# A change to a kernel

A Trainium2 kernel in raw Bass for eight cores. Each change is traced through the code before it is run; then its result is given, and at the end why.

## The inputs

The reference program's inputs, by name, type and shape, before any split over the cores:

~~~text
x: float32 [128, 32, 512]
itok_B_0_15: int32 [128]
itok_B_3_7: int32 [128]
itok_B_2_6: int32 [128]
itok_B_0_7: int32 [128]
itok_B_2182_4065: int32 [128]
_lenS: int32 [128]
L0_cond_weights: float32 [16, 32, 32]
L1_cond_A: float32 [8, 512, 16]
L1_cond_B: float32 [8, 16, 512]
L2_cond_W_gate: float32 [1376, 512]
L2_cond_W_up: float32 [1376, 512]
L2_cond_W_down: float32 [512, 1376]
L2_cond_A_gate: float32 [1, 16, 16, 512]
L2_cond_B_gate: float32 [1, 16, 1376, 16]
L2_cond_A_up: float32 [1, 16, 16, 512]
L2_cond_B_up: float32 [1, 16, 1376, 16]
L2_cond_A_down: float32 [1, 16, 16, 1376]
L2_cond_B_down: float32 [1, 16, 512, 16]
L3_cond_W_sess: float32 [8, 32, 64]
L3_cond_b_sess: float32 [8, 64]
L3_cond_W2: float32 [64, 32]
L3_cond_b2: float32 [32]
~~~

## The kernel

This version passes the check below. Parts that the changes do not touch are left out, as marked.

~~~python
import numpy as np
import concourse.bass as bass
import concourse.mybir as mybir
F32, R32, I32 = mybir.dt.float32, mybir.dt.float32r, mybir.dt.int32
ALU, ACT = mybir.AluOpType, mybir.ActivationFunctionType
CORES = 8
BATCH, CH, T = 128, 32, 512
P = 128
NB = BATCH // CORES
NT = NB * CH
G = NT // P
GB = P // CH
Q = 2
QB = NB // Q
QT = NT // Q
KH = T // P
F = 1376
FC = -(-F // P)
RK = 16
NA0, NA1, NA2, NS = 16, 8, 16, 8
HID, SRC = 64, 32
SIDE = P // 2
SCALE2 = 0.5
EARLY = 4
B0 = EARLY * 2 * P
B1 = 2 * F - B0 + T
DEFER = 5
NOW = FC - DEFER
PARTS = [(g, 0, T) for g in range(G - 1)] + [(G - 1, 0, T // 2), (G - 1, T // 2, T // 2)]
LATE = len(PARTS) - 1
DVE_LOW = (2, LATE)
WRAW, WRING, BRING, DRAW, DRING, ARING = 3, 2, 3, 3, 5, 6
WARM = 7
ADRAW = 3
AW = 32
AS = NB * RK // AW
AU = (FC + 1) // 2
AD_FROM, AD_OVER = 2, 2
RANK_LAG = 3
B3_AT = 3
I_C0, I_C3, I_C2, I_C1, I_LEN, I_SEQ, I_S, I_P0, I_P3, I_P2, I_PD, I_CD = 0, 4, 12, 14, 30, 38, 42, 43, 44, 45, 46, 47
I_CA, I_PA = I_CD + AS, I_CD + AS + G
NI = I_PA + G
K_ID, K_CH, K_AD = 0, P, P + 1
NK = P + 2
def width(c):
    return min(P, F - c * P)
def build_program():
    from contextlib import ExitStack
    nc = bass.Bass("TRN2", target_bir_lowering=False)
    def given(name, shape, dt=F32):
        return nc.dram_tensor(name, shape, dt, kind="ExternalInput").ap()
    x = given("x", [NT, T])
    ids = given("ids", [P, NI], I32)
    consts = given("consts", [P, NK])
    mask8_t = given("mask8_t", [P, QT])
    w0t = given("w0t", [NA0 * CH * GB, P])
    b1t = given("b1t", [P, KH * P])
    a1t = given("a1t", [P, T])
    agu_t = given("agu_t", [2 * NA2 * RK, T])
    ad_t = given("ad_t", [NA2 * RK * GB, FC * AW])
    bt0_t = given("bt0_t", [NA2 * RK, B0])
    bt1_t = given("bt1_t", [NA2 * RK, B1])
# ... lines 64 to 69 left out
    out = nc.dram_tensor("out", [NT, T], F32, kind="ExternalOutput").ap()
    ctx = ExitStack()
    with ctx:
        def sb(name, shape, dt):
            return ctx.enter_context(nc.sbuf_tensor(name, shape, dt))
        def sem(name):
            return ctx.enter_context(nc.semaphore(name))
        def sems(name, n):
            return [sem(f"{name}{i}") for i in range(n)]
        def f(ap):
            return ap.bitcast(F32)
        def at(place):
            here = [place]
            def alloc(name, shape, dt):
                n = 4
                for s in shape[1:]:
                    n *= s
                t = nc.alloc_sbuf_tensor_at(name, shape, dt, offset=here[0])
                here[0] += -(-n // 32) * 32
                return t
            return alloc
        kc = sb("kc", [P, NK], F32)
        mask8 = sb("mask8", [P, QT], F32)
        lead = sb("lead", [P, 1], F32)
        identr = sb("identr", [P, P], R32)
        idt = sb("idt", [P, NI], I32)
        idx0, idx3, idx2 = sb("idx0", [P, G], I32), sb("idx3", [P, 2 * G], I32), sb("idx2", [P, Q], I32)
        idxa, idxd = sb("idxa", [P, G], I32), sb("idxd", [P, AS], I32)
        chosen1 = sb("chosen1", [P, NB], F32)
        live = sb("live", [P, 2 * G], F32)
        seqf = sb("seqf", [P, G], F32)
        steps = sb("steps", [P, T], F32)
        b3raw, b3col = sb("b3raw", [NB, P], F32), sb("b3col", [P, 2 * G], F32)
        b2col = sb("b2col", [P, 1], F32)
        w2raw, w2h, w2l = sb("w2raw", [P, 3 * HID], F32), sb("w2h", [P, 3 * HID], R32), sb("w2l", [P, 3 * HID], R32)
        ident = kc[:, K_ID:K_ID + P]
        at_x = nc.sbuf_base
        xth, xtl = sb("xth", [P, KH, NT], R32), sb("xtl", [P, KH, NT], R32)
        place = at(at_x)
# ... lines 109 to 121 left out
        place = at(at_bt0)
# ... lines 123 to 126 left out
        b1raw, b1h, b1l = sb("b1raw", [P, KH * P], F32), sb("b1h", [P, KH * P], R32), sb("b1l", [P, KH * P], R32)
        a1raw, a1h, a1l = sb("a1raw", [P, T], F32), sb("a1h", [P, T], R32), sb("a1l", [P, T], R32)
        place = at(at_l1)
        w3raw, bdl = place("w3raw", [P, 2 * G, P], F32), place("bdl", [P, G, T], R32)
        at_w0 = nc.sbuf_base
        bdh = sb("bdh", [P, G, T], R32)
        place = at(at_w0)
        w0raw, w0i = place("w0raw", [P, G, P], F32), place("w0i", [P, G, P], F32)
        at_bt1 = nc.sbuf_base
        btraw1 = sb("btraw1", [P, Q, B1], F32)
        agt = at(at_bt1)("agt", [P, G, KH * P], F32)
        at_act = nc.sbuf_base
        actr = sb("actr", [P, ARING, 2, NT], R32)
        acth, actl = actr[:, :, 0, :], actr[:, :, 1, :]
        xraw = at(at_act)("xraw", [P, G, T], F32)
        place = at(at_act)
        x2full = place("x2full", [P, KH, NT], F32)
        tgm = place("tgm", [P, 2, NT], F32)
        adraw = at(at_act + ADRAW * 2 * NT * 4)("adraw", [P, AS, FC * AW], F32)
        assert AS * FC * AW <= (ARING - ADRAW) * 2 * NT
        at_wd = nc.sbuf_base
        wdh, wdl = sb("wdh", [P, DRING, T], R32), sb("wdl", [P, DRING, T], R32)
        aguraw = at(at_wd)("aguraw", [P, G, T], F32)
        at_wgu = nc.sbuf_base
        wgraw = sb("wgraw", [P, WRAW, 2 * KH * P], F32)
        wgh, wgl = sb("wgh", [P, WRING, 2 * KH * P], R32), sb("wgl", [P, WRING, 2 * KH * P], R32)
        bth, btl = sb("bth", [P, BRING, Q, 2 * P], R32), sb("btl", [P, BRING, Q, 2 * P], R32)
        place = at(at_wgu)
# ... lines 155 to 158 left out
        xp = ctx.enter_context(nc.psum_tensor("xp", [P, G, T], F32))
        turn = [ctx.enter_context(nc.psum_tensor(f"turn{i}", [P, 512], F32)) for i in range(3)]
        rank = ctx.enter_context(nc.psum_tensor("rank", [P, 512], F32))
        def x3_sums(n):
            g, a, w = PARTS[n]
            return xp[:, 0, 0:w] if n == LATE else xp[:, g, a:a + w]
        def x3_kept(n):
            return x3f[:, n, :] if n < G - 1 else x3_sums(n)
        def steps_of(n):
            _, a, w = PARTS[n]
            return slice(a, a + w)
        def hidden(n, h):
            if n < G - 1:
                return [[turn[0], turn[1]], [turn[2], rank]][n % 2][h][:]
            w = PARTS[n][2]
            return (rank if n == LATE else turn[2])[:, h * w:(h + 1) * w]
        def mlp_out(n):
            if n < G - 1:
                return hidden(n, 0)
            w = PARTS[n][2]
            return turn[2][:, 0:w] if n == LATE else xp[:, 1, 0:w]
        def second_low(n):
            return (s_gl_dve, DVE_LOW.index(n) + 1) if n in DVE_LOW else (s_gl[1], n + 1 - len([i for i in DVE_LOW if i < n]))
        def before(n):
            return min(n - 2, 1)
        d_ids, d_consts, d_small, d_mask = sem("d_ids"), sem("d_consts"), sem("d_small"), sem("d_mask")
        d_x, d_w0 = sems("d_x", G), sems("d_w0", G)
        d_b1, d_a1 = sem("d_b1"), sem("d_a1")
        d_agu = sems("d_agu", G)
        d_ad, d_bt0, d_bt1, d_w3, d_b3 = (sem(f"d_{n}") for n in ("ad", "bt0", "bt1", "w3", "b3"))
        d_wgu, d_wd = sems("d_wgu", WRAW), sems("d_wd", DRAW)
        d_out = sems("d_out", 2)
        s_warm, s_idx, s_cols, s_steps, s_identr = sem("s_warm"), sem("s_idx"), sem("s_cols"), sem("s_steps"), sem("s_identr")
        s_w0i, s_zero, s_x2f = sem("s_w0i"), sem("s_zero"), sem("s_x2f")
        s_l1wh, s_b1l, s_a1l = sem("s_l1wh"), sem("s_b1l"), sem("s_a1l")
        s_l0, s_x1h, s_x1l, s_x2h, s_x2l = (sem(f"s_{n}") for n in ("l0", "x1h", "x1l", "x2h", "x2l"))
        s_l1a, s_l1b = sem("s_l1a"), sem("s_l1b")
        s_t1m, s_t1h, s_t1l = sem("s_t1m"), sem("s_t1h"), sem("s_t1l")
        s_agut, s_agt = sem("s_agut"), sem("s_agt")
# ... lines 198 to 211 left out
        TURNS = ([("agu", 0), ("t1", 1), ("agu", 1), ("agu", 2), ("agu", 3)]
                 + [(n, c) for c in range(B3_AT + 1) for n in ("gate", "up")]
                 + [("b3", 0)] + [(n, c) for c in range(B3_AT + 1, FC) for n in ("gate", "up")])
        def bank(what):
            return turn[TURNS.index(what) % 3]
        def bank_free(eng, what):
            i = TURNS.index(what)
            if i < 3:
                return
            n, u = TURNS[i - 3]
            eng.wait_ge({"t1": s_t1m, "agu": s_agt, "b3": s_b3c, "gate": s_sil, "up": s_mul}[n], u + 1)
        def side(odd):
            return slice(odd * SIDE, (odd + 1) * SIDE)
        def tokens(ap, odd):
            return ap.rearrange("p (q o n) -> p q o n", o=2, n=P)[:, :, odd, :]
        def half(ap, q):
            return ap[:, :, q * QT:(q + 1) * QT]
        def xp_half(q):
            return xp[:, 2 * q:2 * q + 2, :].rearrange("p b (k n) -> p (b k) n", k=2)
        def t1_bank(q):
            return bank(("t1", q)) if q else rank
        def cols(q):
            return slice(q * QT, (q + 1) * QT)
        def wgu_cols(c):
            return slice(2 * KH * P * c, 2 * KH * P * c + 2 * KH * width(c))
        def raw_b(c):
            m = 2 * width(c)
            return btraw0[:, :, 2 * P * c:2 * P * c + m] if c < EARLY else btraw1[:, :, 2 * P * c - B0:2 * P * c - B0 + m]
        def ad_chunks(u):
            return 2 * u, min(FC, 2 * u + 2)
        def ad_at(c):
            turn_of = c - AD_FROM
            return range(AU * turn_of // AD_OVER, AU * (turn_of + 1) // AD_OVER) if 0 <= turn_of < AD_OVER else range(0)
        def ad_piece(ap, u):
            a, z = ad_chunks(u)
            return ap[:, a:z, :]
        def b_arrived(eng, c):
            eng.wait_ge(*((d_bt0, 16 * Q) if c < EARLY else (d_bt1, 16 * Q)))
        block = ctx.enter_context(nc.Block())
        @block.sync
        def _(sp):
            sp.dma_start(idt[:], ids).then_inc(d_ids, 16)
            def load_x(g):
                sp.dma_start(xraw[:, g, :], x[g * P:(g + 1) * P, :]).then_inc(d_x[g], 16)
            sp.dma_start(kc[:], consts).then_inc(d_consts, 16)
            load_x(0)
            load_x(1)
            sp.dma_start(b1raw[:], b1t).then_inc(d_b1, 16)
            sp.wait_ge(d_x[0], 16)
            load_x(2)
            sp.wait_ge(d_w0[0], 16)
            load_x(3)
            def load_wgu(c):
                if c >= WRAW:
                    sp.wait_ge(s_wgl, c - WRAW + 1)
                sp.dma_start(wgraw[:, c % WRAW, 0:2 * KH * width(c)], wgu_t[:, wgu_cols(c)]).then_inc(d_wgu[c % WRAW], 16)
            def load_wd(c):
                if c >= DRAW:
                    sp.wait_ge(s_wdl, c - DRAW + 1)
                sp.dma_start(wdraw[0:width(c), c % DRAW, :], wd_t[c * P:c * P + width(c), :]).then_inc(d_wd[c % DRAW], 16)
            sp.wait_ge(d_w0[1], 16)
            sp.dma_start(a1raw[:], a1t).then_inc(d_a1, 16)
            sp.wait_ge(d_agu[1], 16)
            load_wgu(0)
            sp.dma_start(mask8[:], mask8_t).then_inc(d_mask, 16)
            sp.wait_ge(d_bt0, 16 * Q)
            load_wgu(1)
            load_wd(0)
            for dst, src in ((w2raw, w2t), (b2col, b2t)):
                sp.dma_start(dst[:], src).then_inc(d_small, 16)
            for c in range(1, FC):
                if c + 1 < FC:
                    load_wgu(c + 1)
                load_wd(c)
            for n, (g, _, _) in enumerate(PARTS):
                sp.wait_ge(*((s_f2, n + 1) if n < G - 1 else (s_f2_last, n - G + 2)))
                sp.dma_start(out[g * P:(g + 1) * P, steps_of(n)], fo[:, g % 2, steps_of(n)]).then_inc(d_out[g % 2], 16)
            for i, done in enumerate(d_out):
                sp.wait_ge(done, 16 * len([g for g, _, _ in PARTS if g % 2 == i]))
        @block.gpsimd
        def _(pool):
            def gather(dst, table, idx, col, done, rows=P):
                nc.gpsimd.indirect_dma_start(
                    dst, None, table, bass.IndirectOffsetOnAxis(idx[0:rows, col:col + 1], 0)).then_inc(done, 16)
            nc.gpsimd.iota(steps[:], pattern=[[1, T]], base=0, channel_multiplier=0,
                           allow_small_or_imprecise_dtypes=True).then_inc(s_steps, 1)
            pool.wait_ge(s_idx, 1)
            for g in range(G):
                gather(w0raw[:, g, :], w0t, idx0, g, d_w0[g])
            pool.wait_ge(s_idx, 5)
            for g in range(G):
                gather(aguraw[:, g, :], agu_t, idxa, g, d_agu[g])
            def low(dst, src, high, s):
                nc.gpsimd.tensor_tensor(dst, src, f(high), ALU.subtract).then_inc(s, 1)
            def b_low(c):
                pool.wait_ge(s_bth, c + 1)
                m = 2 * width(c)
                low(btl[:, c % BRING, :, 0:m], raw_b(c), bth[:, c % BRING, :, 0:m], s_btl)
            def act_low(c):
                pool.wait_ge(s_acth, c + 1)
                m = width(c)
                low(actl[0:m, c % ARING, :], actf[0:m, c % 2, :], acth[0:m, c % ARING, :], s_actl)
            for q in range(Q):
                gather(btraw0[:, q, :], bt0_t, idx2, q, d_bt0)
            def ad_gathers(a, z):
                for b in range(a, z):
                    gather(adraw[:, b, :], ad_t, idxd, b, d_ad)
            pool.wait_ge(s_l1b, Q)
            ad_gathers(0, 2)
            b_low(0)
# ... lines 322 to 340 left out
            def gelu_low(n):
                g, t = PARTS[n][0], steps_of(n)
                pool.wait_ge(s_gh[1], n + 1)
                if n >= 2:
                    pool.wait_ge(s_o, before(n) + 1)
                low(gl[:, g % 2, 1, t], graw[:, g % 2, 1, t], gh[:, g % 2, 1, t], second_low(n)[0])
            def residual(n):
                pool.wait_ge(s_f1, n + 1)
                nc.gpsimd.tensor_tensor(fo[:, n % 2, :], x3_kept(n), fo[:, n % 2, :], ALU.add).then_inc(s_f2, 1)
# ... lines 350 to 356 left out
        def _(act):
            def copy(dst, src, s):
                nc.scalar.activation(dst, src, ACT.Copy).then_inc(s, 1)
            def w_high(c):
                act.wait_ge(d_wgu[c % WRAW], 16 * (c // WRAW + 1))
                if c >= WRING:
                    act.wait_ge(s_up, c - WRING + 1)
                m = 2 * KH * width(c)
                copy(wgh[:, c % WRING, 0:m], wgraw[:, c % WRAW, 0:m], s_wgh)
            def b_high(c):
                b_arrived(act, c)
                if c >= BRING:
                    act.wait_ge(s_up, c - BRING + 1)
                m = 2 * width(c)
                copy(bth[:, c % BRING, :, 0:m], raw_b(c), s_bth)
# ... lines 372 to 378 left out
            def silu(c):
                act.wait_ge(s_gate, c + 1)
                if c >= 2:
                    act.wait_ge(s_mul, c - 1)
                nc.scalar.activation(sil[0:width(c), c % 2, :], bank(("gate", c))[0:width(c), :], ACT.Silu).then_inc(s_sil, 1)
# ... lines 384 to 390 left out
            def x1_high(q):
                act.wait_ge(s_l0, 2 * q + 2)
                copy(half(xth, q), xp_half(q), s_x1h)
            def t1_high(q):
                act.wait_ge(s_t1m, q + 1)
                copy(t1h[:, cols(q)], tm[:, cols(q)], s_t1h)
            def x2_high(q):
                act.wait_ge(s_l1b, q + 1)
                copy(half(xth, q), xp_half(q), s_x2h)
            def x2_full(q):
                act.wait_ge(s_l1b, q + 1)
                copy(half(x2full, q), xp_half(q), s_x2f)
            def agu_copy(g):
                act.wait_ge(s_agut, g + 1)
                copy(agt[:, g, :], bank(("agu", g))[:], s_agt)
            def ad_high(u):
                if u == 0:
                    act.wait_ge(s_adt, AS)
                copy(ad_piece(adh, u), ad_piece(adt, u), s_adh)
            def tg_high(w):
                act.wait_ge(s_tgm, 2 * (w + 1))
                copy(tgu_h[:, w, :], tgm[:, w, :], s_tgh)
            act.wait_ge(s_warm, 1)
            nc.scalar.activation(lead[:], tm[:, 0:1], ACT.Copy)
            act.wait_ge(d_b1, 16)
            copy(b1h[:], b1raw[:], s_l1wh)
            act.wait_ge(d_consts, 16)
            copy(identr[:], ident, s_identr)
            x1_high(0)
            x1_high(1)
            act.wait_ge(d_a1, 16)
            copy(a1h[:], a1raw[:], s_l1wh)
            t1_high(0)
            agu_copy(0)
# ... lines 425 to 505 left out
        def _(dve):
            def low(dst, src, high, s):
                nc.vector.tensor_tensor(dst, src, f(high), ALU.subtract).then_inc(s, 1)
            def w_low(c):
                dve.wait_ge(s_wgh, c + 1)
                m = 2 * KH * width(c)
                low(wgl[:, c % WRING, 0:m], wgraw[:, c % WRAW, 0:m], wgh[:, c % WRING, 0:m], s_wgl)
            def wd_low(c):
                dve.wait_ge(s_wdh, c + 1)
                m = width(c)
                low(wdl[0:m, c % DRING, :], wdraw[0:m, c % DRAW, :], wdh[0:m, c % DRING, :], s_wdl)
            def mul(c):
                dve.wait_ge(s_sil, c + 1)
                dve.wait_ge(s_up, c + 1)
                if c >= 2:
                    dve.wait_ge(s_actl, c - 1)
                m = width(c)
                nc.vector.tensor_tensor(actf[0:m, c % 2, :], bank(("up", c))[0:m, :], sil[0:m, c % 2, :], ALU.mult).then_inc(s_mul, 1)
            def w0_plus(g):
                dve.wait_ge(d_w0[g], 16)
                nc.vector.tensor_tensor(w0i[:, g, :], w0raw[:, g, :], ident, ALU.add).then_inc(s_w0i, 1)
            def x1_low(q):
                dve.wait_ge(s_x1h, q + 1)
                low(half(xtl, q), xp_half(q), half(xth, q), s_x1l)
            def t1_mask(q):
                dve.wait_ge(s_l1a, q + 1)
                nc.vector.tensor_tensor(
                    tm[:, cols(q)].rearrange("p (b c) -> p b c", c=CH), t1_bank(q)[:, 0:QT].rearrange("p (b c) -> p b c", c=CH),
                    chosen1[:, q * QB:(q + 1) * QB].unsqueeze(2).broadcast_to([P, QB, CH]), ALU.mult).then_inc(s_t1m, 1)
            def t1_low(q):
                dve.wait_ge(s_t1h, q + 1)
                low(t1l[:, cols(q)], tm[:, cols(q)], t1h[:, cols(q)], s_t1l)
            def x2_low(q):
                dve.wait_ge(s_x2h, q + 1)
                low(half(xtl, q), xp_half(q), half(xth, q), s_x2l)
            def ad_turn(b):
                nc.vector.transpose(adt[:, :, b * AW:(b + 1) * AW], adraw[:, b, :].rearrange("p (c s) -> p c s", s=AW)).then_inc(s_adt, 1)
            def ad_low(u):
                dve.wait_ge(s_adh, u + 1)
                low(ad_piece(adl, u), ad_piece(adt, u), ad_piece(adh, u), s_adl)
            def tg_mask(w):
                if w == 0:
                    dve.wait_ge(s_l2a, 1)
                    dve.wait_ge(s_zero, 1)
                    dve.wait_ge(d_mask, 16)
                for odd in range(2):
                    src = odd ^ w
                    nc.vector.scalar_tensor_tensor(
                        out=tokens(tgm[side(odd), w, :], odd), in0=tokens(rank[side(src)], odd), scalar=SCALE2,
                        in1=mask8[side(src), src * P:src * P + P].unsqueeze(1).broadcast_to([SIDE, Q, P]),
                        op0=ALU.mult, op1=ALU.mult).then_inc(s_tgm, 1)
            def tg_low(w):
                dve.wait_ge(s_tgh, w + 1)
                low(tgu_l[:, w, :], tgm[:, w, :], tgu_h[:, w, :], s_tgl)
            def const(k):
                return kc[:, k:k + 1]
            nc.vector.memset(tm[:], 0.0).then_inc(s_warm, 1)
            dve.wait_ge(d_ids, 16)
            for dst, o, n, k, per in ((idx0, I_C0, G, I_P0, CH * GB), (idx2, I_C2, Q, I_P2, RK), (idx3, I_C3, 2 * G, I_P3, CH * 2),
                                       (idxd, I_CD, AS, I_PD, RK * GB)):
                nc.vector.scalar_tensor_tensor(out=dst[:], in0=idt[:, o:o + n], scalar=float(per),
                                               in1=idt[:, k:k + 1].broadcast_to([P, n]), op0=ALU.mult, op1=ALU.add).then_inc(s_idx, 1)
            nc.vector.scalar_tensor_tensor(out=idxa[:], in0=idt[:, I_CA:I_CA + G], scalar=float(RK),
                                           in1=idt[:, I_PA:I_PA + G], op0=ALU.mult, op1=ALU.add).then_inc(s_idx, 1)
            dve.wait_ge(d_consts, 16)
            nc.vector.tensor_scalar(chosen1[:], idt[:, I_C1:I_C1 + NB], const(K_AD), None, ALU.is_equal).then_inc(s_cols, 1)
            nc.vector.tensor_scalar(live[:], idt[:, I_LEN:I_LEN + 2 * G], const(K_CH), None, ALU.is_gt).then_inc(s_cols, 1)
            nc.vector.tensor_copy(seqf[:], idt[:, I_SEQ:I_SEQ + G]).then_inc(s_cols, 1)
            nc.vector.memset(tgm[:], 0.0).then_inc(s_zero, 1)
            w0_plus(0)
            w0_plus(1)
            dve.wait_ge(s_l1wh, 1)
            low(b1l[:], b1raw[:], b1h[:], s_b1l)
            w0_plus(2)
            w0_plus(3)
            x1_low(0)
            x1_low(1)
            dve.wait_ge(s_cols, 3)
# ... lines 584 to 633 left out
            def td_mask(odd):
                nc.vector.scalar_tensor_tensor(
                    out=tokens(tm[side(odd)], odd), in0=tokens(rank[side(odd)], odd), scalar=SCALE2,
                    in1=mask8[side(odd), odd * P:odd * P + P].unsqueeze(1).broadcast_to([SIDE, Q, P]),
                    op0=ALU.mult, op1=ALU.mult).then_inc(s_tdm, 1)
            def td_low(odd):
                dve.wait_ge(s_tdh, odd + 1)
                low(tokens(td[side(1 - odd)], odd), tokens(tm[side(odd)], odd), tokens(td[side(odd)], odd), s_tdl)
# ... lines 642 to 645 left out
            def x3_keep(n):
                dve.wait_ge(s_x3, n + 1)
                nc.vector.tensor_copy(x3_kept(n), x3_sums(n)).then_inc(s_x3f, 1)
# ... lines 649 to 662 left out
            def gelu_low(n, sides=(0,)):
                g, t = PARTS[n][0], steps_of(n)
                for h in sides:
                    dve.wait_ge(s_gh[h], n + 1)
                    low(gl[:, g % 2, h, t], graw[:, g % 2, h, t], gh[:, g % 2, h, t], second_low(n)[0] if h else s_gl[0])
# ... lines 668 to 675 left out
            def residual(n):
                g, t = PARTS[n][0], steps_of(n)
                dve.wait_ge(s_f1, n + 1)
                nc.vector.tensor_tensor(fo[:, g % 2, t], x3_kept(n), fo[:, g % 2, t], ALU.add).then_inc(s_f2_last, 1)
# ... lines 680 to 705 left out
        def _(pe):
            def mm(dst, stat, mov, start, stop):
                return nc.tensor.matmul(dst, stat, mov, start=start, stop=stop, skip_group_check=True)
            def passes(dst, sh, sl, mh, ml, first, last):
                mm(dst, sh, mh, first, False)
                mm(dst, sl, mh, False, False)
                return mm(dst, sh, ml, False, last)
            def tr(dst, src, n):
                return nc.tensor.transpose(dst, src, ident[0:n, 0:n])
            def chunk(ap, k):
                return ap[:, k * P:(k + 1) * P]
            def high_passes(dst, sh, sl, mh, first):
                mm(dst, sh, mh, first, False)
                return mm(dst, sl, mh, False, False)
            def layer0(g):
                q = g // 2
                pe.wait_ge(d_x[g], 16)
                pe.wait_ge(s_w0i, g + 1)
                for k in range(KH):
                    last = mm(xp_half(q)[:, k, g % 2 * P:(g % 2 + 1) * P], chunk(xraw[:, g], k), w0i[:, g, :],
                              g % 2 == 0 and k % 2 == 0, False)
                last.then_inc(s_l0, 1)
            def layer1_a(q):
                if q == 0:
                    pe.wait_ge(s_b1l, 1)
                else:
                    bank_free(pe, ("t1", q))
                pe.wait_ge(s_x1h, q + 1)
                for k in range(KH):
                    high_passes(t1_bank(q)[:, 0:QT], chunk(b1h, k), chunk(b1l, k), half(xth, q)[:, k], k == 0)
                pe.wait_ge(s_x1l, q + 1)
                for k in range(KH):
                    last = mm(t1_bank(q)[:, 0:QT], chunk(b1h, k), half(xtl, q)[:, k], False, k == KH - 1)
                last.then_inc(s_l1a, 1)
            def layer1_b(q):
# ... lines 741 to 746 left out
                for k in range(KH):
                    last = mm(xp_half(q)[:, k], chunk(a1h, k), t1l[:, cols(q)], False, True)
                last.then_inc(s_l1b, 1)
            def turn_agu(g):
                pe.wait_ge(d_agu[g], 16)
                bank_free(pe, ("agu", g))
                for k in range(KH):
                    last = tr(chunk(bank(("agu", g)), k), aguraw[:, g, k * P:(k + 1) * P], P)
                last.then_inc(s_agut, 1)
            def rank_gu(g):
                if g == 0:
                    pe.wait_ge(s_t1m, 1)
                pe.wait_ge(s_agt, g + 1)
                pe.wait_ge(s_x2f, g // 2 + 1)
                for k in range(KH):
                    last = mm(chunk(rank, g), chunk(agt[:, g], k), x2full[:, k, g * P:(g + 1) * P], k == 0, k == KH - 1)
                if g == G - 1:
                    last.then_inc(s_l2a, 1)
            def turn_x2(g):
                pe.wait_ge(s_x2l, g // 2 + 1)
                for k in range(KH):
                    nc.tensor.matmul(chunk(xp[:, g], k), x2full[:, k, g * P:(g + 1) * P], ident, start=k == 0, stop=False,
                                     is_transpose=True, skip_group_check=True)
            def gate_up(c):
                m = width(c)
                for w, (name, done) in enumerate((("gate", s_gate), ("up", s_up))):
                    pe.wait_ge(s_wgl, c + 1)
                    bank_free(pe, (name, c))
                    dst = bank((name, c))[0:m, :]
                    for k in range(KH):
                        o = (w * KH + k) * m
                        passes(dst, wgh[:, c % WRING, o:o + m], wgl[:, c % WRING, o:o + m], xth[:, k], xtl[:, k], k == 0, False)
                    if c == 0:
                        pe.wait_ge(s_tgl, w + 1)
                    pe.wait_ge(s_btl, c + 1)
                    for q in range(Q):
                        t, b = slice(q * QT, (q + 1) * QT), slice(w * m, (w + 1) * m)
                        last = passes(dst[:, t], bth[:, c % BRING, q, b], btl[:, c % BRING, q, b],
                                      tgu_h[:, w, t], tgu_l[:, w, t], False, True)
                    last.then_inc(done, 1)
            def down(c, g, dst=None, of=slice(0, T)):
                m, i = width(c), c % ARING
                t = slice(g * P, (g + 1) * P)
                return passes(xp[:, g, of] if dst is None else dst, acth[0:m, i, t], actl[0:m, i, t],
                              wdh[0:m, c % DRING, of], wdl[0:m, c % DRING, of], False, False)
# ... lines 792 to 802 left out
            def parts_ready(c):
                pe.wait_ge(s_actl, c + 1)
                pe.wait_ge(s_wdl, c + 1)
            def down_now(c):
                parts_ready(c)
                for g in range(G):
                    down(c, g)
# ... lines 810 to 827 left out
            def layer3_b(n):
# ... lines 829 to 835 left out
                for h in range(2):
# ... lines 837 to 840 left out
                    last = mm(mlp_out(n), w2h[:, o:o + P], gl[:, g % 2, h, t], False, h == 1)
                last.then_inc(s_o, 1)
            pe.wait_ge(s_warm, 1)
            for _ in range(WARM):
                mm(rank[:, 0:QT], tm[:, 0:P], tm[:, 0:QT], True, True)
            pe.wait_ge(d_consts, 16)
            for g in range(G):
                layer0(g)
            layer1_a(0)
            turn_agu(0)
            layer1_a(1)
            turn_agu(1)
            layer1_b(0)
# ... lines 854 to 878 left out
            def downs(g, chunks):
                for c in chunks:
                    down(NOW + c, g)
            def downs_half(n, chunks):
                for c in chunks:
                    down(NOW + c, G - 1, x3_sums(n), steps_of(n))
# ... lines 885 to 912 left out
    return nc
def tables(a):
    f = lambda name: np.asarray(a[name], dtype=np.float32)
    w0 = np.zeros((NA0, CH, GB, GB, CH), np.float32)
    for j in range(GB):
        w0[:, :, j, j, :] = f("L0_cond_weights")
    w3 = np.zeros((NS, CH, 2, 2, HID), np.float32)
    for j in range(2):
        w3[:, :, j, j, :] = f("L3_cond_W_sess")
    w2 = np.zeros((P, 3 * HID), np.float32)
    for j in range(2):
        w2[HID * j:HID * j + HID, HID + SRC * j:HID + SRC * j + SRC] = f("L3_cond_W2")
    rows = lambda t: t.reshape(NA2 * RK, -1)
    turned = lambda t: t.transpose(0, 2, 1)
    bg, bu = rows(turned(f("L2_cond_B_gate")[0])), rows(turned(f("L2_cond_B_up")[0]))
    wg, wu = (f(n).T.reshape(KH, P, F).transpose(1, 0, 2) for n in ("L2_cond_W_gate", "L2_cond_W_up"))
    cut = [slice(c * P, c * P + width(c)) for c in range(FC)]
    bt = np.concatenate([t[:, s] for s in cut for t in (bg, bu)], 1)
    wgu = np.concatenate([t[:, :, s].reshape(P, -1) for s in cut for t in (wg, wu)], 1)
    ad = np.zeros((NA2, RK, FC * P), np.float32)
    ad[:, :, 0:F] = f("L2_cond_A_down")[0]
    consts = np.zeros((P, NK), np.float32)
    p = np.arange(P)
    consts[:, K_ID:K_ID + P] = np.eye(P)
    consts[:, K_CH] = p % CH
    consts[:, K_AD] = p // RK
    c = np.ascontiguousarray
    return {
        "consts": consts,
        "mask8_t": ((p[:, None] // RK) == (np.arange(QT)[None, :] // CH)).astype(np.float32),
        "w0t": c(w0.reshape(-1, P)),
        "b1t": c(f("L1_cond_B").reshape(NA1 * RK, KH, P).transpose(2, 1, 0).reshape(P, KH * P)),
        "a1t": c(turned(f("L1_cond_A")).reshape(NA1 * RK, T)),
        "agu_t": c(np.concatenate([rows(f("L2_cond_A_gate")[0]), rows(f("L2_cond_A_up")[0])], 0)),
        "ad_t": c(ad.reshape(NA2, RK, FC, GB, AW).transpose(0, 1, 3, 2, 4).reshape(NA2 * RK * GB, FC * AW)),
        "bt0_t": c(bt[:, 0:B0]),
        "bt1_t": c(np.concatenate([bt[:, B0:], rows(turned(f("L2_cond_B_down")[0]))], 1)),
        "wgu_t": c(wgu),
        "wd_t": c(f("L2_cond_W_down").T),
        "w3t": c(w3.reshape(-1, P)),
        "b3t": c(np.concatenate([f("L3_cond_b_sess")] * 2, 1)),
        "w2t": w2,
        "b2t": c(np.tile(f("L3_cond_b2"), GB).reshape(P, 1)),
    }
def integers(a, core):
    own = lambda name: np.asarray(a[name], dtype=np.int32)[core * NB:(core + 1) * NB]
    by_group = lambda v: np.repeat(v.reshape(G, GB), CH, 1).T
    by_side = lambda v: np.tile(np.repeat(v.reshape(2 * G, 2), CH, 1), (1, 2)).T
    ids = np.zeros((P, NI), np.int32)
    ids[:, I_C0:I_C0 + G] = by_group(own("itok_B_0_15"))
    ids[:, I_C3:I_C3 + 2 * G] = by_side(own("itok_B_0_7"))
    ids[:, I_C2:I_C2 + Q] = np.repeat(own("itok_B_2_6").reshape(Q, QB), RK, 1).T
    ids[:, I_C1:I_C1 + NB] = own("itok_B_3_7")[None, :]
    ids[:, I_LEN:I_LEN + 2 * G] = by_side(own("_lenS"))
    ids[:, I_SEQ:I_SEQ + G] = by_group(own("itok_B_2182_4065"))
    ids[0:NB, I_S] = own("itok_B_0_7")
    p = np.arange(P)
    ids[:, I_CD:I_CD + AS] = own("itok_B_2_6").reshape(AS, 2).T[p % AW // RK]
    ids[:, I_PD] = p % RK * GB + p // AW
    ids[:, I_CA:I_CA + G] = np.tile(np.repeat(own("itok_B_2_6").reshape(G, GB), RK, 1), (1, 2)).T
    ids[:, I_PA:I_PA + G] = (p % RK)[:, None] + NA2 * RK * ((p // SIDE)[:, None] ^ (np.arange(G) % 2)[None, :])
    ids[:, I_P0], ids[:, I_P3], ids[:, I_P2] = (p % CH) * GB + p // CH, (p % CH) * 2 + (p % SIDE) // CH, p % RK
    return ids
def kernel(**inputs):
    from concourse.bass_utils import run_bass_kernel_spmd
    nc = build_program()
    shared = tables(inputs)
    x = np.asarray(inputs["x"], dtype=np.float32).reshape(CORES, NT, T)
    maps = [dict(shared, x=np.ascontiguousarray(x[i]), ids=integers(inputs, i)) for i in range(CORES)]
    res = run_bass_kernel_spmd(nc, maps, core_ids=list(range(CORES)))
    return np.stack([res.results[i]["out"] for i in range(CORES)]).reshape(BATCH, CH, T)
~~~

## The check

Each version is built for the chip and then run in the instruction-level simulator with its race detector on. The run must end, and the outputs must be finite and agree with the reference within bounds. A version can fail by a data race, a semaphore race, a deadlock, NaN or inf, wrong values, a read of memory that it has not written, or a refusal by the build. The simulator fills memory that was never written with NaN and refuses most reads of bytes that still belong to an earlier tile.

## Change 1, to the kernel above

~~~diff
--- before.py
+++ after.py
@@ -30,19 +30,20 @@
 LATE = len(PARTS) - 1
 DVE_LOW = (2, LATE)
 WRAW, WRING, BRING, DRAW, DRING, ARING = 3, 2, 3, 3, 5, 6
-WARM = 7
+WARM = 5
 ADRAW = 3
+POOL_PICK = (1, 3)
 AW = 32
 AS = NB * RK // AW
 AU = (FC + 1) // 2
 AD_FROM, AD_OVER = 2, 2
 RANK_LAG = 3
 B3_AT = 3
-I_C0, I_C3, I_C2, I_C1, I_LEN, I_SEQ, I_S, I_P0, I_P3, I_P2, I_PD, I_CD = 0, 4, 12, 14, 30, 38, 42, 43, 44, 45, 46, 47
-I_CA, I_PA = I_CD + AS, I_CD + AS + G
-NI = I_PA + G
-K_ID, K_CH, K_AD = 0, P, P + 1
-NK = P + 2
+I_C0, I_C3, I_C2, I_C1, I_LEN, I_SEQ, I_S, I_P3, I_P2, I_PD, I_CD = 0, 4, 12, 14, 30, 38, 42, 43, 44, 45, 46
+I_KIND = I_CD + AS
+NI = I_KIND + NA0
+K_CH, K_AD, K_UNIT = 0, 1, 2
+NK = K_UNIT + CH
 def width(c):
     return min(P, F - c * P)
 def build_program():
@@ -50,14 +51,14 @@
     nc = bass.Bass("TRN2", target_bir_lowering=False)
     def given(name, shape, dt=F32):
         return nc.dram_tensor(name, shape, dt, kind="ExternalInput").ap()
-    x = given("x", [NT, T])
-    ids = given("ids", [P, NI], I32)
-    consts = given("consts", [P, NK])
+    x = given("x", [P, G * T])
+    ids = given("ids", [P, NI + NK], I32)
+    eye = given("eye", [P, P])
     mask8_t = given("mask8_t", [P, QT])
-    w0t = given("w0t", [NA0 * CH * GB, P])
+    w0t = given("w0t", [P, CH * NA0])
     b1t = given("b1t", [P, KH * P])
     a1t = given("a1t", [P, T])
-    agu_t = given("agu_t", [2 * NA2 * RK, T])
+    agu_t = given("agu_t", [NA2 * RK, 2 * T])
     ad_t = given("ad_t", [NA2 * RK * GB, FC * AW])
     bt0_t = given("bt0_t", [NA2 * RK, B0])
     bt1_t = given("bt1_t", [NA2 * RK, B1])
@@ -88,13 +89,12 @@
                 here[0] += -(-n // 32) * 32
                 return t
             return alloc
-        kc = sb("kc", [P, NK], F32)
+        ident = sb("ident", [P, P], F32)
         mask8 = sb("mask8", [P, QT], F32)
         lead = sb("lead", [P, 1], F32)
         identr = sb("identr", [P, P], R32)
-        idt = sb("idt", [P, NI], I32)
-        idx0, idx3, idx2 = sb("idx0", [P, G], I32), sb("idx3", [P, 2 * G], I32), sb("idx2", [P, Q], I32)
-        idxa, idxd = sb("idxa", [P, G], I32), sb("idxd", [P, AS], I32)
+        idt = sb("idt", [P, NI + NK], I32)
+        idx3, idx2, idxd = sb("idx3", [P, 2 * G], I32), sb("idx2", [P, Q], I32), sb("idxd", [P, AS], I32)
         chosen1 = sb("chosen1", [P, NB], F32)
         live = sb("live", [P, 2 * G], F32)
         seqf = sb("seqf", [P, G], F32)
@@ -102,7 +102,7 @@
         b3raw, b3col = sb("b3raw", [NB, P], F32), sb("b3col", [P, 2 * G], F32)
         b2col = sb("b2col", [P, 1], F32)
         w2raw, w2h, w2l = sb("w2raw", [P, 3 * HID], F32), sb("w2h", [P, 3 * HID], R32), sb("w2l", [P, 3 * HID], R32)
-        ident = kc[:, K_ID:K_ID + P]
+        kc = idt[:, NI:NI + NK].bitcast(F32)
         at_x = nc.sbuf_base
         xth, xtl = sb("xth", [P, KH, NT], R32), sb("xtl", [P, KH, NT], R32)
         place = at(at_x)
@@ -131,10 +131,11 @@
         at_w0 = nc.sbuf_base
         bdh = sb("bdh", [P, G, T], R32)
         place = at(at_w0)
-        w0raw, w0i = place("w0raw", [P, G, P], F32), place("w0i", [P, G, P], F32)
+        w0raw, w0i = place("w0raw", [P, CH, NA0], F32), place("w0i", [P, G, P], F32)
+        chosen0, w0sel = place("chosen0", [P, G, NA0], F32), place("w0sel", [P, G, CH], F32)
         at_bt1 = nc.sbuf_base
         btraw1 = sb("btraw1", [P, Q, B1], F32)
-        agt = at(at_bt1)("agt", [P, G, KH * P], F32)
+        agt = at(at_bt1)("agt", [P, Q, 2, KH * P], F32)
         at_act = nc.sbuf_base
         actr = sb("actr", [P, ARING, 2, NT], R32)
         acth, actl = actr[:, :, 0, :], actr[:, :, 1, :]
@@ -143,10 +144,11 @@
         x2full = place("x2full", [P, KH, NT], F32)
         tgm = place("tgm", [P, 2, NT], F32)
         adraw = at(at_act + ADRAW * 2 * NT * 4)("adraw", [P, AS, FC * AW], F32)
+        w0pick = at(at_act + ADRAW * 2 * NT * 4)("w0pick", [P, G, CH, NA0], F32)
         assert AS * FC * AW <= (ARING - ADRAW) * 2 * NT
         at_wd = nc.sbuf_base
         wdh, wdl = sb("wdh", [P, DRING, T], R32), sb("wdl", [P, DRING, T], R32)
-        aguraw = at(at_wd)("aguraw", [P, G, T], F32)
+        aguraw = at(at_wd)("aguraw", [P, Q, 2 * T], F32)
         at_wgu = nc.sbuf_base
         wgraw = sb("wgraw", [P, WRAW, 2 * KH * P], F32)
         wgh, wgl = sb("wgh", [P, WRING, 2 * KH * P], R32), sb("wgl", [P, WRING, 2 * KH * P], R32)
@@ -182,13 +184,14 @@
         def before(n):
             return min(n - 2, 1)
         d_ids, d_consts, d_small, d_mask = sem("d_ids"), sem("d_consts"), sem("d_small"), sem("d_mask")
-        d_x, d_w0 = sems("d_x", G), sems("d_w0", G)
+        d_x, d_w0 = sems("d_x", Q), sem("d_w0")
         d_b1, d_a1 = sem("d_b1"), sem("d_a1")
-        d_agu = sems("d_agu", G)
+        d_agu = sems("d_agu", Q)
         d_ad, d_bt0, d_bt1, d_w3, d_b3 = (sem(f"d_{n}") for n in ("ad", "bt0", "bt1", "w3", "b3"))
         d_wgu, d_wd = sems("d_wgu", WRAW), sems("d_wd", DRAW)
         d_out = sems("d_out", 2)
         s_warm, s_idx, s_cols, s_steps, s_identr = sem("s_warm"), sem("s_idx"), sem("s_cols"), sem("s_steps"), sem("s_identr")
+        s_chosen0, s_picked = sem("s_chosen0"), sem("s_picked")
         s_w0i, s_zero, s_x2f = sem("s_w0i"), sem("s_zero"), sem("s_x2f")
         s_l1wh, s_b1l, s_a1l = sem("s_l1wh"), sem("s_b1l"), sem("s_a1l")
         s_l0, s_x1h, s_x1l, s_x2h, s_x2l = (sem(f"s_{n}") for n in ("l0", "x1h", "x1l", "x2h", "x2l"))
@@ -247,20 +250,21 @@
             return ap[:, a:z, :]
         def b_arrived(eng, c):
             eng.wait_ge(*((d_bt0, 16 * Q) if c < EARLY else (d_bt1, 16 * Q)))
+        def pick_w0(engine, g):
+            return engine.tensor_tensor(w0pick[:, g], w0raw[:], chosen0[:, g, :].unsqueeze(1).broadcast_to([P, CH, NA0]), ALU.mult)
         block = ctx.enter_context(nc.Block())
         @block.sync
         def _(sp):
             sp.dma_start(idt[:], ids).then_inc(d_ids, 16)
-            def load_x(g):
-                sp.dma_start(xraw[:, g, :], x[g * P:(g + 1) * P, :]).then_inc(d_x[g], 16)
-            sp.dma_start(kc[:], consts).then_inc(d_consts, 16)
+            def load_x(q):
+                sp.dma_start(xraw[:, 2 * q:2 * q + 2, :].rearrange("p g t -> p (g t)"),
+                             x[:, 2 * q * T:(2 * q + 2) * T]).then_inc(d_x[q], 16)
+            sp.dma_start(w0raw[:].rearrange("p d k -> p (d k)"), w0t).then_inc(d_w0, 16)
             load_x(0)
+            sp.dma_start(b1raw[:], b1t).then_inc(d_b1, 16)
             load_x(1)
-            sp.dma_start(b1raw[:], b1t).then_inc(d_b1, 16)
-            sp.wait_ge(d_x[0], 16)
-            load_x(2)
-            sp.wait_ge(d_w0[0], 16)
-            load_x(3)
+            sp.dma_start(ident[:], eye).then_inc(d_consts, 16)
+            sp.dma_start(a1raw[:], a1t).then_inc(d_a1, 16)
             def load_wgu(c):
                 if c >= WRAW:
                     sp.wait_ge(s_wgl, c - WRAW + 1)
@@ -269,9 +273,7 @@
                 if c >= DRAW:
                     sp.wait_ge(s_wdl, c - DRAW + 1)
                 sp.dma_start(wdraw[0:width(c), c % DRAW, :], wd_t[c * P:c * P + width(c), :]).then_inc(d_wd[c % DRAW], 16)
-            sp.wait_ge(d_w0[1], 16)
-            sp.dma_start(a1raw[:], a1t).then_inc(d_a1, 16)
-            sp.wait_ge(d_agu[1], 16)
+            sp.wait_ge(d_agu[0], 16)
             load_wgu(0)
             sp.dma_start(mask8[:], mask8_t).then_inc(d_mask, 16)
             sp.wait_ge(d_bt0, 16 * Q)
@@ -295,12 +297,14 @@
                     dst, None, table, bass.IndirectOffsetOnAxis(idx[0:rows, col:col + 1], 0)).then_inc(done, 16)
             nc.gpsimd.iota(steps[:], pattern=[[1, T]], base=0, channel_multiplier=0,
                            allow_small_or_imprecise_dtypes=True).then_inc(s_steps, 1)
+            pool.wait_ge(d_w0, 16)
+            pool.wait_ge(s_chosen0, 1)
+            for g in POOL_PICK:
+                pick_w0(nc.gpsimd, g).then_inc(s_picked, 1)
             pool.wait_ge(s_idx, 1)
-            for g in range(G):
-                gather(w0raw[:, g, :], w0t, idx0, g, d_w0[g])
-            pool.wait_ge(s_idx, 5)
-            for g in range(G):
-                gather(aguraw[:, g, :], agu_t, idxa, g, d_agu[g])
+            pool.wait_ge(d_x[1], 16)
+            for q in range(Q):
+                gather(aguraw[:, q, :], agu_t, idx2, q, d_agu[q])
             def low(dst, src, high, s):
                 nc.gpsimd.tensor_tensor(dst, src, f(high), ALU.subtract).then_inc(s, 1)
             def b_low(c):
@@ -313,6 +317,7 @@
                 low(actl[0:m, c % ARING, :], actf[0:m, c % 2, :], acth[0:m, c % ARING, :], s_actl)
             for q in range(Q):
                 gather(btraw0[:, q, :], bt0_t, idx2, q, d_bt0)
+            pool.wait_ge(s_idx, 3)
             def ad_gathers(a, z):
                 for b in range(a, z):
                     gather(adraw[:, b, :], ad_t, idxd, b, d_ad)
@@ -400,9 +405,9 @@
             def x2_full(q):
                 act.wait_ge(s_l1b, q + 1)
                 copy(half(x2full, q), xp_half(q), s_x2f)
-            def agu_copy(g):
-                act.wait_ge(s_agut, g + 1)
-                copy(agt[:, g, :], bank(("agu", g))[:], s_agt)
+            def agu_copy(i):
+                act.wait_ge(s_agut, i + 1)
+                copy(agt[:, i // 2, i % 2, :], bank(("agu", i))[:], s_agt)
             def ad_high(u):
                 if u == 0:
                     act.wait_ge(s_adt, AS)
@@ -414,10 +419,10 @@
             nc.scalar.activation(lead[:], tm[:, 0:1], ACT.Copy)
             act.wait_ge(d_b1, 16)
             copy(b1h[:], b1raw[:], s_l1wh)
-            act.wait_ge(d_consts, 16)
-            copy(identr[:], ident, s_identr)
             x1_high(0)
             x1_high(1)
+            act.wait_ge(d_consts, 16)
+            copy(identr[:], ident[:], s_identr)
             act.wait_ge(d_a1, 16)
             copy(a1h[:], a1raw[:], s_l1wh)
             t1_high(0)
@@ -521,9 +526,15 @@
                     dve.wait_ge(s_actl, c - 1)
                 m = width(c)
                 nc.vector.tensor_tensor(actf[0:m, c % 2, :], bank(("up", c))[0:m, :], sil[0:m, c % 2, :], ALU.mult).then_inc(s_mul, 1)
+            def w0_sum(g):
+                if g in POOL_PICK:
+                    dve.wait_ge(s_picked, POOL_PICK.index(g) + 1)
+                nc.vector.tensor_reduce(w0sel[:, g, :], w0pick[:, g], axis=mybir.AxisListType.X, op=ALU.add)
             def w0_plus(g):
-                dve.wait_ge(d_w0[g], 16)
-                nc.vector.tensor_tensor(w0i[:, g, :], w0raw[:, g, :], ident, ALU.add).then_inc(s_w0i, 1)
+                for j in range(GB):
+                    own = slice(j * CH, (j + 1) * CH)
+                    last = nc.vector.tensor_tensor(w0i[own, g, own], w0sel[own, g, :], kc[own, K_UNIT:NK], ALU.add)
+                last.then_inc(s_w0i, 1)
             def x1_low(q):
                 dve.wait_ge(s_x1h, q + 1)
                 low(half(xtl, q), xp_half(q), half(xth, q), s_x1l)
@@ -549,10 +560,9 @@
                     dve.wait_ge(s_zero, 1)
                     dve.wait_ge(d_mask, 16)
                 for odd in range(2):
-                    src = odd ^ w
                     nc.vector.scalar_tensor_tensor(
-                        out=tokens(tgm[side(odd), w, :], odd), in0=tokens(rank[side(src)], odd), scalar=SCALE2,
-                        in1=mask8[side(src), src * P:src * P + P].unsqueeze(1).broadcast_to([SIDE, Q, P]),
+                        out=tokens(tgm[side(odd), w, :], odd), in0=tokens(rank[side(w)], odd), scalar=SCALE2,
+                        in1=mask8[side(w), w * P:w * P + P].unsqueeze(1).broadcast_to([SIDE, Q, P]),
                         op0=ALU.mult, op1=ALU.mult).then_inc(s_tgm, 1)
             def tg_low(w):
                 dve.wait_ge(s_tgh, w + 1)
@@ -560,24 +570,28 @@
             def const(k):
                 return kc[:, k:k + 1]
             nc.vector.memset(tm[:], 0.0).then_inc(s_warm, 1)
+            nc.vector.memset(w0i[:], 0.0)
             dve.wait_ge(d_ids, 16)
-            for dst, o, n, k, per in ((idx0, I_C0, G, I_P0, CH * GB), (idx2, I_C2, Q, I_P2, RK), (idx3, I_C3, 2 * G, I_P3, CH * 2),
-                                       (idxd, I_CD, AS, I_PD, RK * GB)):
+            nc.vector.tensor_tensor(chosen0[:], idt[:, I_C0:I_C0 + G].unsqueeze(2).broadcast_to([P, G, NA0]),
+                                    idt[:, I_KIND:I_KIND + NA0].unsqueeze(1).broadcast_to([P, G, NA0]), ALU.is_equal).then_inc(s_chosen0, 1)
+            def indices(dst, o, n, k, per):
                 nc.vector.scalar_tensor_tensor(out=dst[:], in0=idt[:, o:o + n], scalar=float(per),
                                                in1=idt[:, k:k + 1].broadcast_to([P, n]), op0=ALU.mult, op1=ALU.add).then_inc(s_idx, 1)
-            nc.vector.scalar_tensor_tensor(out=idxa[:], in0=idt[:, I_CA:I_CA + G], scalar=float(RK),
-                                           in1=idt[:, I_PA:I_PA + G], op0=ALU.mult, op1=ALU.add).then_inc(s_idx, 1)
-            dve.wait_ge(d_consts, 16)
+            indices(idx2, I_C2, Q, I_P2, RK)
+            dve.wait_ge(d_w0, 16)
+            for g in range(G):
+                if g not in POOL_PICK:
+                    pick_w0(nc.vector, g)
+                w0_sum(g)
+                w0_plus(g)
+            indices(idx3, I_C3, 2 * G, I_P3, CH * 2)
+            indices(idxd, I_CD, AS, I_PD, RK * GB)
             nc.vector.tensor_scalar(chosen1[:], idt[:, I_C1:I_C1 + NB], const(K_AD), None, ALU.is_equal).then_inc(s_cols, 1)
             nc.vector.tensor_scalar(live[:], idt[:, I_LEN:I_LEN + 2 * G], const(K_CH), None, ALU.is_gt).then_inc(s_cols, 1)
             nc.vector.tensor_copy(seqf[:], idt[:, I_SEQ:I_SEQ + G]).then_inc(s_cols, 1)
             nc.vector.memset(tgm[:], 0.0).then_inc(s_zero, 1)
-            w0_plus(0)
-            w0_plus(1)
             dve.wait_ge(s_l1wh, 1)
             low(b1l[:], b1raw[:], b1h[:], s_b1l)
-            w0_plus(2)
-            w0_plus(3)
             x1_low(0)
             x1_low(1)
             dve.wait_ge(s_cols, 3)
@@ -719,7 +733,7 @@
                 return mm(dst, sl, mh, False, False)
             def layer0(g):
                 q = g // 2
-                pe.wait_ge(d_x[g], 16)
+                pe.wait_ge(d_x[q], 16)
                 pe.wait_ge(s_w0i, g + 1)
                 for k in range(KH):
                     last = mm(xp_half(q)[:, k, g % 2 * P:(g % 2 + 1) * P], chunk(xraw[:, g], k), w0i[:, g, :],
@@ -747,25 +761,26 @@
                 for k in range(KH):
                     last = mm(xp_half(q)[:, k], chunk(a1h, k), t1l[:, cols(q)], False, True)
                 last.then_inc(s_l1b, 1)
-            def turn_agu(g):
-                pe.wait_ge(d_agu[g], 16)
-                bank_free(pe, ("agu", g))
+            def turn_agu(i):
+                pe.wait_ge(d_agu[i // 2], 16)
+                bank_free(pe, ("agu", i))
                 for k in range(KH):
-                    last = tr(chunk(bank(("agu", g)), k), aguraw[:, g, k * P:(k + 1) * P], P)
+                    last = tr(chunk(bank(("agu", i)), k), chunk(aguraw[:, i // 2], i % 2 * KH + k), P)
                 last.then_inc(s_agut, 1)
             def rank_gu(g):
                 if g == 0:
                     pe.wait_ge(s_t1m, 1)
-                pe.wait_ge(s_agt, g + 1)
+                pe.wait_ge(s_agt, 2 * (g // 2) + 2)
+                own = g % 2 * SIDE
                 pe.wait_ge(s_x2f, g // 2 + 1)
                 for k in range(KH):
-                    last = mm(chunk(rank, g), chunk(agt[:, g], k), x2full[:, k, g * P:(g + 1) * P], k == 0, k == KH - 1)
+                    last = mm(chunk(rank, g), agt[:, g // 2, :, k * P + own:k * P + own + SIDE], x2full[:, k, g * P:(g + 1) * P], k == 0, k == KH - 1)
                 if g == G - 1:
                     last.then_inc(s_l2a, 1)
             def turn_x2(g):
                 pe.wait_ge(s_x2l, g // 2 + 1)
                 for k in range(KH):
-                    nc.tensor.matmul(chunk(xp[:, g], k), x2full[:, k, g * P:(g + 1) * P], ident, start=k == 0, stop=False,
+                    nc.tensor.matmul(chunk(xp[:, g], k), x2full[:, k, g * P:(g + 1) * P], ident[:], start=k == 0, stop=False,
                                      is_transpose=True, skip_group_check=True)
             def gate_up(c):
                 m = width(c)
@@ -843,10 +858,10 @@
             pe.wait_ge(s_warm, 1)
             for _ in range(WARM):
                 mm(rank[:, 0:QT], tm[:, 0:P], tm[:, 0:QT], True, True)
-            pe.wait_ge(d_consts, 16)
             for g in range(G):
                 layer0(g)
             layer1_a(0)
+            pe.wait_ge(d_consts, 16)
             turn_agu(0)
             layer1_a(1)
             turn_agu(1)
@@ -913,9 +928,6 @@
     return nc
 def tables(a):
     f = lambda name: np.asarray(a[name], dtype=np.float32)
-    w0 = np.zeros((NA0, CH, GB, GB, CH), np.float32)
-    for j in range(GB):
-        w0[:, :, j, j, :] = f("L0_cond_weights")
     w3 = np.zeros((NS, CH, 2, 2, HID), np.float32)
     for j in range(2):
         w3[:, :, j, j, :] = f("L3_cond_W_sess")
@@ -931,19 +943,15 @@
     wgu = np.concatenate([t[:, :, s].reshape(P, -1) for s in cut for t in (wg, wu)], 1)
     ad = np.zeros((NA2, RK, FC * P), np.float32)
     ad[:, :, 0:F] = f("L2_cond_A_down")[0]
-    consts = np.zeros((P, NK), np.float32)
     p = np.arange(P)
-    consts[:, K_ID:K_ID + P] = np.eye(P)
-    consts[:, K_CH] = p % CH
-    consts[:, K_AD] = p // RK
     c = np.ascontiguousarray
     return {
-        "consts": consts,
+        "eye": np.eye(P, dtype=np.float32),
         "mask8_t": ((p[:, None] // RK) == (np.arange(QT)[None, :] // CH)).astype(np.float32),
-        "w0t": c(w0.reshape(-1, P)),
+        "w0t": c(np.tile(f("L0_cond_weights").transpose(1, 2, 0).reshape(CH, CH * NA0), (GB, 1))),
         "b1t": c(f("L1_cond_B").reshape(NA1 * RK, KH, P).transpose(2, 1, 0).reshape(P, KH * P)),
         "a1t": c(turned(f("L1_cond_A")).reshape(NA1 * RK, T)),
-        "agu_t": c(np.concatenate([rows(f("L2_cond_A_gate")[0]), rows(f("L2_cond_A_up")[0])], 0)),
+        "agu_t": c(np.concatenate([rows(f("L2_cond_A_gate")[0]), rows(f("L2_cond_A_up")[0])], 1)),
         "ad_t": c(ad.reshape(NA2, RK, FC, GB, AW).transpose(0, 1, 3, 2, 4).reshape(NA2 * RK * GB, FC * AW)),
         "bt0_t": c(bt[:, 0:B0]),
         "bt1_t": c(np.concatenate([bt[:, B0:], rows(turned(f("L2_cond_B_down")[0]))], 1)),
@@ -958,7 +966,7 @@
     own = lambda name: np.asarray(a[name], dtype=np.int32)[core * NB:(core + 1) * NB]
     by_group = lambda v: np.repeat(v.reshape(G, GB), CH, 1).T
     by_side = lambda v: np.tile(np.repeat(v.reshape(2 * G, 2), CH, 1), (1, 2)).T
-    ids = np.zeros((P, NI), np.int32)
+    ids = np.zeros((P, NI + NK), np.int32)
     ids[:, I_C0:I_C0 + G] = by_group(own("itok_B_0_15"))
     ids[:, I_C3:I_C3 + 2 * G] = by_side(own("itok_B_0_7"))
     ids[:, I_C2:I_C2 + Q] = np.repeat(own("itok_B_2_6").reshape(Q, QB), RK, 1).T
@@ -969,15 +977,18 @@
     p = np.arange(P)
     ids[:, I_CD:I_CD + AS] = own("itok_B_2_6").reshape(AS, 2).T[p % AW // RK]
     ids[:, I_PD] = p % RK * GB + p // AW
-    ids[:, I_CA:I_CA + G] = np.tile(np.repeat(own("itok_B_2_6").reshape(G, GB), RK, 1), (1, 2)).T
-    ids[:, I_PA:I_PA + G] = (p % RK)[:, None] + NA2 * RK * ((p // SIDE)[:, None] ^ (np.arange(G) % 2)[None, :])
-    ids[:, I_P0], ids[:, I_P3], ids[:, I_P2] = (p % CH) * GB + p // CH, (p % CH) * 2 + (p % SIDE) // CH, p % RK
+    ids[:, I_KIND:I_KIND + NA0] = np.arange(NA0)[None, :]
+    ids[:, I_P3], ids[:, I_P2] = (p % CH) * 2 + (p % SIDE) // CH, p % RK
+    consts = np.zeros((P, NK), np.float32)
+    consts[:, K_CH], consts[:, K_AD] = p % CH, p // RK
+    consts[:, K_UNIT:] = (p % CH)[:, None] == np.arange(CH)[None, :]
+    ids[:, NI:] = consts.view(np.int32)
     return ids
 def kernel(**inputs):
     from concourse.bass_utils import run_bass_kernel_spmd
     nc = build_program()
     shared = tables(inputs)
-    x = np.asarray(inputs["x"], dtype=np.float32).reshape(CORES, NT, T)
+    x = np.asarray(inputs["x"], dtype=np.float32).reshape(CORES, G, P, T).transpose(0, 2, 1, 3).reshape(CORES, P, G * T)
     maps = [dict(shared, x=np.ascontiguousarray(x[i]), ids=integers(inputs, i)) for i in range(CORES)]
     res = run_bass_kernel_spmd(nc, maps, core_ids=list(range(CORES)))
     return np.stack([res.results[i]["out"] for i in range(CORES)]).reshape(BATCH, CH, T)
~~~

### Trace

1. The diff in order.
- `WARM` 7 to 5, and new `POOL_PICK = (1, 3)`. The id columns are renumbered, and `I_KIND` and `K_UNIT` are added.
- Inputs `x`, `ids`, `w0t` and `agu_t` take new shapes, and `eye` replaces `consts`.
- `ident` is a tensor of its own. `kc` becomes a float view of `idt`. `idx0` and `idxa` go.
- `w0raw` is reshaped. `chosen0` and `w0sel` sit in the `bdh` area, `w0pick` over the `adraw` bytes. `agt` and `aguraw` are reshaped.
- `d_x` and `d_agu` have two entries, `d_w0` is one semaphore, and `s_chosen0` and `s_picked` are new.
- The SP order changes, and w0 comes by a plain load.
- Pool picks groups 1 and 3, then gathers `aguraw` with `idx2`.
- ACT indexes `agt` by half and kind, and `identr` moves later.
- DVE gets `w0_sum`, a four-block `w0_plus`, a memset of `w0i`, the `chosen0` comparison and a new `tg_mask` source.
- PE changes `layer0`, `turn_agu`, `rank_gu` and the place of the `d_consts` wait.
- Host tables follow.

2. Do the overlays fit?
- NT = 512, G = 4, and one `actr` slot is 2·512·4 = 4096 B. `xraw` takes bytes 0..8192 of the activation area. `w0pick` starts at 12288 and takes 4·32·16·4 = 8192, ending at 20480, inside the 24576 B ring.
- At `at_w0`: 2048 + 2048 + 256 + 512 = 4864 B, against 8192 for `bdh`.
- `agt` is 8192 B under `btraw1` (2·2240·4 = 17920). `aguraw` is 8192 B under 20480.
- All fit.

3. Can `adraw` overwrite `w0pick` too early? The Pool runs `pool.wait_ge(s_l1b, Q)` before `ad_gathers(0, 2)`. `s_l1b` follows layer 0, which waits for `s_w0i` = 4, raised after the last `w0_plus`, which sits behind the last reduce on DVE. The reuse is late enough.

4. Semaphore counts.
- `idx2` makes `s_idx` 1, `idx3` 2 and `idxd` 3. Pool waits for 1 before the `aguraw` gathers and for 3 before the `ad` gathers.
- `s_picked` goes 1 for g = 1 and 2 for g = 3, and `w0_sum` waits for exactly `POOL_PICK.index(g) + 1`.
- Pool waits on `s_chosen0`, raised before any DVE wait on Pool. DVE's `d_w0` wait depends on SP's second load, which waits for nothing.
- No cycle appears in the printed lines.

5. Rank layout. `idx2` puts 8 batches × 16 rows in one half, gate and up side by side in 1024 columns.
- `turn_agu(i)` uses half i//2 and kind i%2. For g = 1, `own` = 64 selects the second four batches, and the stationary operand has 2 × 64 = 128 columns: gate in rows 0..63, up in 64..127.
- `rank_gu(1)` waits for `s_agt` 2, `rank_gu(3)` for 4, both covering their half.
- `tg_mask(w)` reads `rank[side(w)]` with `mask8[side(w), w*P:...]`. For w = 1, rows 64.. give p//16 = 4.. and columns 128.. give 4.., so the diagonal matches. Output goes to `side(odd)`, where the odd group's batches lie in the `bt` gather.
- The values agree.

6. Layer 0 values. `w0t` is (c, d, k) tiled over four blocks. `chosen0` is 1 where k equals the token kind of the partition's batch. The sum over k gives w[kind, c, d], and `K_UNIT` adds 1 where c = d. The blocks land at `w0i[own, g, own]`, the old block diagonal. Host `x` is transposed to [P, G·T], matching `xraw`. Each pick is finite, since `w0raw` is fully loaded.

7. Operand legality. `w0sel[own, ...]` and `kc[own, ...]` start at partition 32j alike, so the Trainium skill's hang with two SBUF inputs in different quadrants does not arise. The Pool product touches SBUF only. `kc` is covered by DVE's `d_ids` wait, and `ident` by the `d_consts` waits on PE and ACT. Nothing illegal is visible.

8. DVE neighbours, g = 0. The order is `pick_w0(nc.vector, 0)`, then `nc.vector.tensor_reduce(w0sel[:, 0, :], w0pick[:, 0], ...)`, then four `tensor_tensor` reading `w0sel[own, 0, :]`.
- What orders the reduce after the product has landed? On DVE the product's `pick_w0(nc.vector, g)` carries no `.then_inc`, and `w0_sum(0)` skips its only wait because 0 is not in `POOL_PICK`. Nothing orders the pair except issue on the queue.
- What orders the first `w0_plus` block after the reduce? The reduce has no increment either, and `w0_plus` has no wait.
- The Trainium skill's VectorE page warns that the flush after each DVE op does not make a same-engine read-after-write safe. It measured stale reads of the previous op's output tail, removed by a semaphore or an intervening DVE op.

9. Might neighbouring blocks serve as the intervening op? For j = 3, three instructions lie between the reduce and the read. For j = 0 none does, and none lies between product and reduce. For g = 1 the product comes from Pool and is waited for, but reduce to `w0_plus` is again adjacent; g = 2 repeats g = 0 and g = 3 repeats g = 1. So the unordered read occurs in all four groups.

10. Other same-engine pairs. `nc.vector.memset(w0i[:], 0.0)` has no increment and `w0_plus` rewrites its diagonal blocks. `chosen0` raises `s_chosen0`, but only Pool waits on it, while DVE's own pick for g = 0 reads it after `indices(idx2, ...)` and the `d_w0` wait, neither tied to its completion. PE's `s_w0i` wait does not repair what came before.

11. Is such a pair treated as ordered elsewhere in this kernel? DVE writes `tgm` by memset with `s_zero`, then runs `dve.wait_ge(s_zero, 1)` before rewriting it. It raises `s_cols` and then has `dve.wait_ge(s_cols, 3)` before the masks. `t1_low` after `t1_mask` goes round through ACT. The printed code closes DVE-to-DVE dependencies with completion waits, and the new chain drops that.

12. Left-out lines (`layer1_b`, `down_rank`, `x3_high` and others) do not lie between these DVE instructions, so they cannot order them.

13. Weighing. Layout, counts and space hold. The chain product → `w0pick` → reduce → `w0sel` → add has no completion wait, on every schedule and from g = 0. A race detector should report it before any value is compared. The forecast is a data race on `w0pick` or `w0sel`, possibly first on `chosen0`. The remaining doubt is whether the detector takes DVE queue order as enough.

Verdict before the run: it fails with a data race (chance of passing: 10 in 100).

### Result

The version was refused by the build.

~~~text
AssertionError: matmul: the stationary operand (lhsT) lowers to [[2048, 128], [512, 2], [1, 64]], which must be a [K, M] pattern with exactly one free dimension (got 3 dims including the partition dim); slice or rearrange lhsT so its free dims merge (the compiler back end: "RHS AP can only have one free dimension")
  line 719, in build_program: @block.tensor
  line 873, in _: rank_gu(g)
  line 777, in rank_gu: last = mm(chunk(rank, g), agt[:, g // 2, :, k * P + own:k * P + own + SIDE], x2full[:, k, g * P:(g + 1) * P], k == 0, k == KH - 1)
  line 722, in mm: return nc.tensor.matmul(dst, stat, mov, start=start, stop=stop, skip_group_check=True)
~~~

## Why change 1 failed

Another version passed the same check. Against the failing version (the hunks that bear on the fault; 4 others are left out):

~~~diff
--- before.py
+++ after.py
@@ -135,7 +135,7 @@
         chosen0, w0sel = place("chosen0", [P, G, NA0], F32), place("w0sel", [P, G, CH], F32)
         at_bt1 = nc.sbuf_base
         btraw1 = sb("btraw1", [P, Q, B1], F32)
-        agt = at(at_bt1)("agt", [P, Q, 2, KH * P], F32)
+        agt = at(at_bt1)("agt", [P, Q, 2 * KH, 2, SIDE], F32)
         at_act = nc.sbuf_base
         actr = sb("actr", [P, ARING, 2, NT], R32)
         acth, actl = actr[:, :, 0, :], actr[:, :, 1, :]
@@ -407,7 +408,7 @@
                 copy(half(x2full, q), xp_half(q), s_x2f)
             def agu_copy(i):
                 act.wait_ge(s_agut, i + 1)
-                copy(agt[:, i // 2, i % 2, :], bank(("agu", i))[:], s_agt)
+                copy(agt[:, i // 2, :, i % 2, :], bank(("agu", i))[:].rearrange("p (k n) -> p k n", n=SIDE), s_agt)
             def ad_high(u):
                 if u == 0:
                     act.wait_ge(s_adt, AS)
@@ -771,10 +778,9 @@
                 if g == 0:
                     pe.wait_ge(s_t1m, 1)
                 pe.wait_ge(s_agt, 2 * (g // 2) + 2)
-                own = g % 2 * SIDE
                 pe.wait_ge(s_x2f, g // 2 + 1)
                 for k in range(KH):
-                    last = mm(chunk(rank, g), agt[:, g // 2, :, k * P + own:k * P + own + SIDE], x2full[:, k, g * P:(g + 1) * P], k == 0, k == KH - 1)
+                    last = mm(chunk(rank, g), agt[:, g // 2, 2 * k + g % 2, :, :].rearrange("p w n -> p (w n)"), x2full[:, k, g * P:(g + 1) * P], k == 0, k == KH - 1)
                 if g == G - 1:
                     last.then_inc(s_l2a, 1)
             def turn_x2(g):
~~~

The rule comes from the message: a matmul's stationary operand must be a [K, M] pattern with exactly one free dimension. `rank_gu` passes `agt[:, g // 2, :, k * P + own:k * P + own + SIDE]`, cut from `agt` declared `[P, Q, 2, KH * P]`. A partition row holds 2·2·512 = 2048 elements. The gate/up axis steps 512 with count 2, and the slice steps 1 with count 64. The two merge only if the outer step equals 64, and it is 512, so the operand lowers to `[[2048, 128], [512, 2], [1, 64]]`. The builder's matmul check raises the assertion while the PE block is traced, at `rank_gu`.

The repair declares `agt` as `[P, Q, 2 * KH, 2, SIDE]`. `agu_copy` writes kind `i % 2` through a view with `n=SIDE`. The read `agt[:, g // 2, 2 * k + g % 2, :, :]` is then 2·64 = 128 adjacent elements, merged by `"p w n -> p (w n)"`. This cures the fault: the operand holds the same values, gate in the first 64 columns and up in the next 64, and the interleaving moves to the ACT copy's destination.

On a chip. The build refuses this version, so no program exists and nothing reaches a chip.

The trace in hindsight. Step 7 went wrong. It said "Nothing illegal is visible" after looking at the new DVE and Pool operands, `kc` and `ident`, and never at the matmul operand. Step 5 had the pattern in hand, "2 × 64 = 128 columns", but counted columns without writing the strides. The declaration `[P, Q, 2, KH * P]` and the slice of `SIDE` columns show step 512 against a run of 64. The builder's rule is not stated in the Trainium skill; it has to be known.

Steps 8 to 10 named a second fault, missing completion waits on DVE. No run of this version shows it (not run), since the build stopped first. The VectorE page supports the hazard. The passing version adds `s_pick_dve`, `s_summed` and `dve.wait_ge(s_chosen0, 1)`, in hunks that are not printed here. What step 10 says of the `w0i` memset is true of the printed code: it has no increment, and `w0_plus` rewrites its diagonal blocks. Step 13 and the verdict were wrong about the result: they forecast a report from the race detector, but the build refused the program before any detector could run.

To carry over. When a change re-slices a tensor used as a matmul's stationary operand, write out its step and count pairs and check that the free dimensions merge into one, before counting columns or tracing values.
